# A change to a kernel

A Trainium2 kernel in raw Bass. Each change is traced through the code before it is run; then its result is given, and at the end why.

## The inputs

The reference program's inputs, by name, type and shape:

~~~text
x: float32 [4, 512, 256]
ctx_768: float32 [4, 1601, 192]
L0_attn_Wq: float32 [256, 256]
L0_attn_Wk: float32 [256, 256]
L0_attn_Wv: float32 [256, 256]
L0_attn_Wo: float32 [256, 256]
L0_attn_gamma: float32 [16]
L0_attn_beta: float32 [16]
L0_xattn_Wq: float32 [256, 512]
L0_xattn_Wk: float32 [192, 512]
L0_xattn_Wv: float32 [192, 512]
L0_xattn_Wo: float32 [512, 256]
L0_xattn_bo: float32 [256]
L0_ffn_gate_w: float32 [8, 256]
L0_ffn_w1: float32 [8, 512, 256]
L0_ffn_w2: float32 [8, 256, 512]
L0_ffn_w3: float32 [8, 512, 256]
~~~

## The kernel

This version passes the check below. Parts that the changes do not touch are left out, as marked.

~~~python
import concourse.bass as bass
from concourse import mybir
from contextlib import ExitStack
B, T, D = 4, 512, 256
P = 128
NT = T // P
KC = D // P
SH, SF = 16, 16
L, C = 1601, 192
XH, XD = 8, 64
INNER = XH * XD
E, FF = 8, 512
# ... lines 13 to 15 left out
QUADS = SH // 4
# ... lines 17 to 21 left out
SLOTS_E = B * T
NBLK = TOP * B * T // P + E - 1
NBT = NBLK + 1
EARLY = TOP * (B - 1) * T // P - (E - 1)
# ... lines 26 to 30 left out
def decoder_layer(nc, x, xt, ctxt, wqkv, wo_s, gamma, beta, wq, wk, wv, wo_x, bo, gate, w1, w3, w2, out):
# ... lines 32 to 37 left out
    with ctx:
        def sem(name):
            return ctx.enter_context(nc.semaphore(name))
        def keep(name, shape, dt=f32):
            return ctx.enter_context(nc.sbuf_tensor(name, shape, dt))
        def stage_buffers(stack):
            return lambda name, shape, dt=f32: stack.enter_context(nc.sbuf_tensor(name, shape, dt))
# ... lines 45 to 53 left out
        PS = ctx.enter_context(nc.psum_tensor("PS", [P, 8, 512], f32))
# ... lines 55 to 63 left out
        WSh, WSl = ss("WSh", [P, KC, 4 * D], f32r), ss("WSl", [P, KC, 4 * D], f32r)
        xt_raw = ss("xt_raw", [P, KC, T])
        xt_h, xt_l = ss("xt_h", [P, KC, T], f32r), ss("xt_l", [P, KC, T], f32r)
# ... lines 67 to 72 left out
        Vn = ss("Vn", [P, NT, D])
# ... lines 74 to 77 left out
        qT = ss("qT", [P, 2, 2, T], f32r)
        kT = ss("kT", [P, 2, 4, T], f32r)
        A = ss("A", [P, 8, T])
        VS = ss("VS", [P, NT, SH, 2 * SF])
        osb = ss("osb", [P, 2, T])
# ... lines 83 to 85 left out
        y_h, y_l = ss("y_h", [P, KC, T], f32r), ss("y_l", [P, KC, T], f32r)
# ... lines 87 to 94 left out
        x1_h, x1_l = sxx("x1_h", [P, KC, T], f32r), sxx("x1_l", [P, KC, T], f32r)
# ... lines 96 to 102 left out
        PX = sxx("PX", [P, NP, 2, T])
# ... lines 104 to 108 left out
        QH, QL = sxx("QH", [P, 2, T], f32r), sxx("QL", [P, 2, T], f32r)
        MR = sxx("MR", [P, 2, T], f32r)
        one_row = sxx("one_row", [P, P], f32r)
        sum64 = sxx("sum64", [P, XD])
        acc = sxx("acc", [P, 2, 2, T])
        O_raw = sxx("O_raw", [P, T])
        TR = sxx("TR", [P, 2, T])
# ... lines 116 to 118 left out
        OHL = sxx("OHL", [P, 2, T], f32r)
        O_h, O_l = OHL[:, 0, :], OHL[:, 1, :]
        u32, i32 = mybir.dt.uint32, mybir.dt.int32
        xT = sxx("xT", [P, KC, T])
# ... lines 123 to 183 left out
        Y = nc.dram_tensor("Y", (B * T * TOP, D), f32, kind="Internal").ap()
        def bank(k, n=512, rows=P):
            return PS[0:rows, k, 0:n]
# ... lines 187 to 191 left out
        def split3(pe, o, lh, ll, rh, rl, first, last):
            pe.matmul(o, lh, rh, start=first, stop=False)
            pe.matmul(o, lh, rl, start=False, stop=False)
            return pe.matmul(o, ll, rh, start=False, stop=last)
# ... lines 196 to 205 left out
        v_out, vs_ok = sem("v_out"), sem("vs_ok")
# ... lines 207 to 212 left out
        tq_mm, tk_mm, qT_ok, kT_ok = sem("tq_mm"), sem("tk_mm"), sem("qT_ok"), sem("kT_ok")
        sc_mm, sqr_ok, mask_ok, av_mm = sem("sc_mm"), sem("sqr_ok"), sem("mask_ok"), sem("av_mm")
# ... lines 215 to 322 left out
        PROLOGUE = [("xcopy",), ("ctx", 0), ("xt", 0), ("xt", 1), ("ctx", 1), ("ctx", 2), ("q", 0), ("ctx", 3)]
        for k in range(NB):
            PROLOGUE += [("k", 0, k)] + ([("max", 0, v) for v in range(NT * k - NT, NT * k)] if k >= 1 else [])
        PROLOGUE += [("max", 0, v) for v in range(NMX - NT, NMX)] + [("v", 0), ("mrow", 0)]
        MISC_KINDS = ("xt", "q", "k", "v", "mrow", "total", "wo", "ft", "gate", "ranks", "counts")
        ORDER = [(0, s) for s in PROLOGUE]
        for bb in range(B):
            ORDER += [(bb + d, s) for p in range(PAIRS) for j in range(NL) for d, s in beside(p, j, bb == 0, bb < B - 1)]
        ORDER += [(B - 1, s) for at in sorted(FINISH) for s in FINISH[at]]
        MISC = {bs: n for n, bs in enumerate(bs for bs in ORDER if bs[1][0] in MISC_KINDS)}
        HIGH = {bs: n for n, bs in enumerate(bs for bs in MISC if bs[1][0] in ("xt", "q", "k"))}
        def misc(b, s):
            return MISC[(b, s)]
        def highs(b, s):
            return HIGH[(b, s)]
        def before(b, p):
            return (b, p - 1) if p >= 1 else (b - 1, PAIRS - 1)
        BY_PE = 0
        def last_sums(b, p, t):
            return b == B - 1 and p == PAIRS - 1 and t >= NL - BY_PE
        def added(b, p, t):
            return ADDS * (PAIRS * b + p) + max(t, 1)
        def turn_bank(j):
            return 5 if j == 0 else 4
        BUFFER = (0, 2, 5)
        def score_buffer(u):
            issued = (u - 1) % NL
            return BUFFER[1] if 3 <= issued <= 10 or issued in (1, 12) else BUFFER[0]
        def max_buffer(b, p, v):
            if isinstance(b, int) and b == 0 and p == 0:
                return BUFFER[(v + 1) % 3]
            return BUFFER[2 * (v % 2)]
        USES = [(0, s, max_buffer(0, 0, s[2])) for s in PROLOGUE if s[0] == "max"] + [(0, ("scores", 0), score_buffer(0))]
        for bb in range(B):
            for u in range(U):
                if u + 1 < U or bb < B - 1:
                    USES.append((bb + (u + 1) // U, ("scores", (u + 1) % U), score_buffer((u + 1) % U)))
                USES += [(bb + d, s, max_buffer(bb + d, s[1], s[2])) for d, s in maxima(u // NL, u % NL, bb < B - 1)]
        LAST = {}
        for n, (bb, use, at) in enumerate(USES):
            earlier = [(eb, eu) for eb, eu, ea in USES[:n] if ea == at]
            LAST[(bb, use)] = earlier[-1] if earlier else None
        def buffer_read(eng, b, use):
            last = LAST[(b, use)]
            if last is None:
                return
            lb, lu = last
            if lu[0] == "scores":
                eng.wait_ge(exp_ok, U * lb + lu[1] + 1)
            else:
                eng.wait_ge(mx_ok, NMX * (PAIRS * lb + lu[1]) + lu[2] + 1)
        SLOTS = QUADS * NT
        def alongside(n, b):
            first, more = b == 0, b < B - 1
            rest = {0: [("back", 3), ("quad", 3)], 1: [("yt", 0)], 2: [("yt", 1)], 4: [("out", 0)],
                    5: [("out", 1)], 6: [("stats",)], 7: [("rsqrt",)], 8: [("norm",)]}
            own = {0: [("vs", 3)]}
            for g in range(QUADS - 1):
                if g >= 1:
                    own.setdefault(NT * g - 1, []).extend([("turn q", g + 1, 0), ("turn k", g + 1, 0)])
                own.setdefault(NT * g, []).extend([("turn q", g + 1, 1), ("turn k", g + 1, 1)])
                own.setdefault(NT * g + 6, []).extend([("back", g), ("quad", g)])
            ahead = {9: [("split", 0)], 10: [("split", 1)], 11: [("split", 2)], 12: [("split", 3), ("vs", 0)],
# ... lines 386 to 398 stand in the diff
        FEATURES = ("project qk", "project v", "vcopy", "centre", "square", "variance", "deviation", "normalise", "affine")
        OPENING = [("x",)] + [(kind, 0) for kind in FEATURES[0:5]]
        for i in range(NT):
            OPENING += [(kind, i + 1) for kind in FEATURES[0:5] if i + 1 < NT] + [(kind, i) for kind in FEATURES[5:]] \
                + ([("split", i - 1)] if i >= 1 else [])
        OPENING += [("split", NT - 1)] + [("vs", g) for g in range(3)] \
            + [("turn " + part, g, q) for g, q in ((0, 0), (0, 1), (1, 0)) for part in "qk"]
        CLOSING = [("back", 3), ("quad", 3), ("yt", 0), ("yt", 1), ("out", 0), ("out", 1), ("stats",), ("rsqrt",), ("norm",)]
        def started(b, n, least):
            return n >= least or not (isinstance(b, int) and b == 0)
        block = ctx.enter_context(nc.Block())
        @block.sync
        def _(sp):
            sp.dma_start(raw[:, 0:2, 0:3 * D], wqkv.rearrange("(c p) n -> p c n", p=P)).then_inc(ld_q, 16)
            sp.dma_start(gam[:, :], gamma.partition_broadcast(P)).then_inc(ld_w, 16)
            sp.dma_start(bet[:, :], beta.partition_broadcast(P)).then_inc(ld_w, 16)
            sp.dma_start(raw[:, 0:2, 3 * D:4 * D], wo_s.rearrange("(c p) n -> p c n", p=P)).then_inc(ld_w, 16)
            sp.dma_start(X[:, :, 0:D], x.rearrange("b (i p) d -> p (b i) d", p=P)).then_inc(ld_x, 16)
            sp.dma_start(raw[:, 2, :].rearrange("p (c n) -> p c n", c=KC),
                         wq.rearrange("(c p) n -> p c n", p=P)).then_inc(ld_w2, 16)
            sp.dma_start(raw[:, 3, :].rearrange("p (c n) -> p c n", c=PAIRS),
                         wo_x.rearrange("(c p) n -> p c n", p=P)).then_inc(ld_w2, 16)
            sp.dma_start(bo_t[:, :], bo.partition_broadcast(P)).then_inc(ld_bo, 16)
            sp.wait_ge(w_lo, 2)
            for k, w in ((0, wk), (1, wv)):
                sp.dma_start(raw[:, k, 0:INNER], w[0:P, :]).then_inc(ld_w2, 16)
                for half in range(2):
                    sp.dma_start(raw[64 * half:64 * half + 64, k, INNER:], w[P:C, :]).then_inc(ld_w2, 16)
            with sp.Fori(1, B) as b:
                hold(sp, xt_lo, b)
                sp.dma_start(xt_raw[:, :, :], xt[bass.ds(b, 1)].rearrange("o (c p) t -> p (o c) t", p=P)).then_inc(ld_xt, 16)
            def context_in(b, k):
                if not (isinstance(b, int) and b == 0):
                    hold(sp, c_lo, 8 * b + 2 * k - 2)
                n = BEDGE[k + 1] - BEDGE[k]
                cols = slice(BEDGE[k], BEDGE[k + 1])
                cb = ctxt[bass.ds(b, 1)].rearrange("o c l -> (o c) l")
                sp.dma_start(raw_context(b, k)[:, 0, :], cb[0:P, cols]).then_inc(ld_c[k % 2], 16)
                for half in range(2):
                    sp.dma_start(raw_context(b, k)[64 * half:64 * half + 64, 1, :], cb[P:C, cols]).then_inc(ld_c[k % 2], 16)
            sp.wait_ge(w_lo, 6)
            for k in range(NB):
                context_in(0, k)
            sp.wait_ge(x1_ok, NT * B)
            sp.dma_start(G[:, :, :], gate.rearrange("(c p) e -> p c e", p=P)).then_inc(ld_g, 16)
            with sp.Fori(1, B) as b:
                for k in range(NB):
                    context_in(b, k)
            sp.wait_ge(misc_mm, misc(B - 1, ("mrow", PAIRS - 1)) + 1)
            def load_up(e):
                for m, w in enumerate((w1, w3)):
                    sp.dma_start(W13[:, e, m, :, :], w[e].rearrange("(c p) n -> p c n", p=P)).then_inc(ld_e[e % 2], 16)
            def load_down(e):
                sp.dma_start(W2[:, e, :, :], w2[e].rearrange("(c p) n -> p c n", p=P)).then_inc(ld_d[e % 2], 16)
            load_up(0)
            for e in range(E):
                if e + 1 < E:
                    load_up(e + 1)
                sp.wait_ge(ld_e[e % 2], 32 * (e // 2 + 1))
                sp.nop(nofuse=True).then_inc(w_ok, 1)
            sp.wait_ge(st_mm, U * B)
            load_down(0)
# ... lines 461 to 467 left out
            for h in range(2 * B):
                rows = slice(T * h, T * (h + 1))
                sp.dma_start(yl[:, h // 2, 2 * (h % 2):2 * (h % 2) + 2, :], Y[rows, :].rearrange("(i p k) d -> p i (k d)", p=P, k=TOP))\
# ... lines 471 to 479 left out
        def _(pool):
# ... lines 481 to 490 left out
            def attention(b, more):
                for n in range(SLOTS):
                    for j in range(4):
                        u, c = 4 * n + j, n % NT
                        hold(pool, sqr_ok, 64 * b + u + 1)
                        blk = A[:, u % 8, P * c:P * c + P]
# ... lines 497 to 565 left out
            pool.iota(ramp[:, 1, 0:NBT], pattern=[[P, NBT]], base=0, channel_multiplier=1).then_inc(iota_ok, 1)
            pool.iota(ramp[:, 1, 48:48 + B * NT], pattern=[[TOP * P, B * NT]], base=0, channel_multiplier=TOP).then_inc(iota_ok, 1)
            pool.wait_ge(iota_ok, 3)
            pool.tensor_copy(X[:, :, D:D + 1].rearrange("p t o -> p (t o)"), ramp[:, 1, 48:48 + B * NT]).then_inc(tok_ok, 1)
            pool.tensor_copy(number[:, :], ramp[:, 0, 0:NBT]).then_inc(low_ok, 1)
            pool.tensor_copy(place[:, :], ramp[:, 1, 0:NBT]).then_inc(low_ok, 1)
            pool.iota(ramp[:, 1, 64:64 + NT * E].rearrange("p (i e) -> p i e", e=E), pattern=[[0, NT], [SLOTS_E, E]], base=0,
                      channel_multiplier=0).then_inc(iota_ok, 1)
            pool.iota(ramp[:, 2, :].rearrange("p (e k) -> p e k", e=E), pattern=[[0, E], [P, P // E]], base=0,
                      channel_multiplier=0).then_inc(iota_ok, 1)
            pool.memset(ones[:, :], 1.0).then_inc(low_ok, 1)
            pool.memset(upper[:, :], 1.0).then_inc(low_ok, 1)
            pool.memset(lower[:, :, :], 1.0).then_inc(low_ok, 1)
            pool.memset(upto[:, :, :], 1.0).then_inc(low_ok, 1)
            pool.wait_ge(low_ok, 6)
            pool.affine_select(out=upper[:, :], in_=upper[:, :], compare_op=ALU.is_gt, fill=0.0, base=0,
                               pattern=[[1, P]], channel_multiplier=-1).then_inc(low_ok, 1)
            pool.affine_select(out=lower[:, :, :], in_=lower[:, :, :], compare_op=ALU.is_gt, fill=0.0, base=0,
                               pattern=[[1, E], [-1, E]], channel_multiplier=0).then_inc(low_ok, 1)
            pool.affine_select(out=upto[:, :, :], in_=upto[:, :, :], compare_op=ALU.is_ge, fill=0.0, base=0,
                               pattern=[[1, E], [-1, E]], channel_multiplier=0).then_inc(low_ok, 1)
            pool.wait_ge(iota_ok, 5)
            pool.tensor_copy(region[:, :, :], ramp[:, 1, 64:64 + NT * E].rearrange("p (i e) -> p i e", e=E)).then_inc(low_ok, 1)
            pool.tensor_copy(fills[:, :, :], ramp[:, 2, :].rearrange("p (e k) -> p e k", e=E)).then_inc(low_ok, 1)
            pool.wait_ge(tok_ok, 1)
            pool.wait_ge(ld_z, 16 * (E + 1))
            cross_attention(0, True, True)
            for b in range(1, B - 1):
                cross_attention(b, False, True)
            cross_attention(B - 1, False, False)
            def results_out(j):
                pool.wait_ge(goal_ok, j + 1)
                pool.wait_ge(ys_ok, j + 1)
                pool.indirect_dma_start(Y[:, :], bass.IndirectOffsetOnAxis(ap=goal_u[:, j:j + 1], axis=0), yb[:, j % 3, :], None,
                                        bounds_check=B * T * TOP - 1, oob_is_err=False).then_inc(y_sc[j % 3], 16)
            for j in range(NBLK):
                for s in FINISH.get((j, 0), []):
                    step(B - 1, s)
                if j >= 1:
                    results_out(j - 1)
                for s in FINISH.get((j, 1), []):
                    step(B - 1, s)
            results_out(NBLK - 1)
            for tb in range(B):
                pool.wait_ge(flnv_ok, 2 * tb + 2)
                if tb >= 2:
                    pool.wait_ge(x3_ok, NT * (tb - 1))
                pool.tensor_tensor(ln_r2[:, tb % 2, :], ln_v2[:, tb % 2, :], neg_half[:, 0:NT], ALU.pow).then_inc(flnp_ok, 1)
                pool.wait_ge(flnp_ok, tb + 1)
                pool.tensor_tensor(ln_nb[:, tb % 2, :], ln_nm[:, tb % 2, :], ln_r2[:, tb % 2, :], ALU.mult).then_inc(flnr_ok, 1)
        @block.scalar
        def _(act):
            act.dma_start(xt_raw[:, :, :], xt[0].rearrange("(c p) t -> p c t", p=P)).then_inc(ld_xt, 16)
            act.wait_ge(ld_q, 16)
            act.copy(WSh[:, :, 0:3 * D], raw[:, 0:2, 0:3 * D]).then_inc(w_hi, 1)
            def x_high(t):
                act.wait_ge(ld_xt, 16 * t + 16)
                if t >= 1:
                    act.wait_ge(qk_mm, NT * t)
                    act.wait_ge(v_mm, NT * t)
                act.copy(xt_h[:, :, :], xt_raw[:, :, :]).then_inc(xt_hi, 1)
            def values_copy(t, i):
# ... lines 628 to 634 stand in the diff
                act.wait_ge(cen_ok, NT * t + i + 1)
                act.activation(feat[:, i, :], cen[:, i % 2, :], ACT.Square).then_inc(sq_ok, 1)
            def deviation(t, i):
                act.wait_ge(var_ok, NT * t + i + 1)
                act.activation(g_sd[:, i % 2, :], g_var[:, i % 2, :], ACT.Sqrt).then_inc(sd_ok, 1)
            def high(t, i):
                if started(t, 0, 1):
                    act.wait_ge(tk_mm, 8 * t)
                act.wait_ge(feat_ok, NT * t + i + 1)
                f = feat[:, i, :].rearrange("p (s h f) -> p s h f", s=2, f=SF)
                act.copy(QX[:, i, :, 0:2, :], f[:, 0].unsqueeze(2).broadcast_to([P, SH, 2, SF])).then_inc(hi_ok, 1)
                act.copy(KX[:, i, :, 0:4:2, :], f[:, 1].unsqueeze(2).broadcast_to([P, SH, 2, SF])).then_inc(hi_ok, 1)
            def values_in(t, g):
                act.wait_ge(v_out, NT * t + NT)
                if started(t, 0, 1):
                    act.wait_ge(av_mm, 16 * t - 16 + 4 * g + 4)
                act.copy(VS[:, :, 4 * g:4 * g + 4, 0:SF],
                         Vn[:, :, 4 * SF * g:4 * SF * (g + 1)].rearrange("p i (h f) -> p i h f", f=SF)).then_inc(vs_ok, 1)
            def turn(b, g, q):
                act.wait_ge(tq_mm, 8 * b + 2 * g + q + 1)
                act.copy(qT[:, g % 2, q, :], bank(0)).then_inc(qT_ok, 1)
            def cross_weight_high(n):
                dst = (WKh, WVh, WQh, WOh)[n]
                act.wait_ge(ld_w2, 16 * 8)
                act.copy(dst[:, :, :], raw[:, n, :].rearrange("p (c n) -> p c n", c=dst.shape[1])).then_inc(w_hi, 1)
            def step(b, s):
                kind, i = s[0], s[-1]
                if kind == "x":
                    x_high(b)
                if kind == "vcopy":
                    values_copy(b, i)
                if kind == "square":
                    squares(b, i)
                if kind == "deviation":
                    deviation(b, i)
                if kind == "split":
                    high(b, i)
                if kind == "vs":
                    values_in(b, i)
                if kind == "turn q":
                    turn(b, s[1], s[2])
                if kind == "yt":
                    act.wait_ge(yt_mm, KC * b + i + 1)
                    act.copy(y_h[:, i, :], bank(7)).then_inc(yh_ok, 1)
                if kind == "weights":
                    cross_weight_high(i)
            def squared_scores(b, n):
                for j in range(4):
                    u, c = 4 * n + j, n % NT
# ... lines 684 to 690 stand in the diff
                    if n + 1 < SLOTS:
                        squared_scores(b, n + 1)
                    elif more:
                        squared_scores(b + 1, 0)
                    for d, s in others_first(alongside(n, b)):
                        step(b + d, s)
            for s in OPENING:
                step(0, s)
                if s == ("x",):
                    act.wait_ge(ld_w, 16 * N_LDW)
                    act.copy(WSh[:, :, 3 * D:], raw[:, 0:2, 3 * D:]).then_inc(w_hi, 1)
            flat = XG.rearrange("r c -> (r c)")
            given = x.rearrange("b t d -> (b t d)")
            for k in range(E):
                act.dma_start(flat[B * T * D * k:B * T * D * (k + 1)].rearrange("(p f) -> p f", p=P),
                              given.rearrange("(p f) -> p f", p=P)).then_inc(ld_z, 16)
            left = E * SLOTS_E * RW - E * B * T * D
            act.dma_start(flat[E * B * T * D:].rearrange("(p f) -> p f", p=P),
                          given[0:left].rearrange("(p f) -> p f", p=P)).then_inc(ld_z, 16)
            squared_scores(0, 0)
            step(1, ("x",))
            for b in range(B):
                attention(b, b < B - 1)
            for s in CLOSING:
                step(B - 1, s)
            def context_high(b, k):
                n, lo, hi = BEDGE[k + 1] - BEDGE[k], BEDGE[k], BEDGE[k + 1]
                if started(b, 0, 1):
                    act.wait_ge(ld_c[k % 2], 96 * b + 48 * (k // 2 + 1))
                else:
                    act.wait_ge(ld_c[0], 96)
                    act.wait_ge(ld_c[1], 96)
                if started(b, k, 1):
                    act.wait_ge(c_lo, 8 * b + 2 * k)
                if k == 0 and started(b, 0, 1):
                    act.wait_ge(misc_mm, misc(b - 1, ("k", PAIRS - 1, NB - 1)) + 1)
                act.copy(Ch[:, lo:hi], raw_context(b, k)[:, 0, :]).then_inc(c_hi, 1)
                act.copy(Cc[0:64, lo:hi], raw_context(b, k)[0:64, 1, :]).then_inc(c_hi, 1)
                act.copy(c_tmp[64:P, 0:n], raw_context(b, k)[64:P, 1, :]).then_inc(c_hi, 1)
            def step(b, s):
                kind = s[0]
                if kind == "ctx":
                    context_high(b, s[1])
                if kind == "xcopy":
                    if started(b, 0, 1):
                        act.wait_ge(head_ok, PAIRS * (b - 1) + PAIRS - 2)
                    act.copy(xs[:, :, :], X[:, bass.ds(NT * b, NT), 0:D]).then_inc(xs_ok, 1)
                if kind == "ocopy":
                    p = s[1]
                    act.wait_ge(pv_mm, U * b + NL * (p + 1))
                    if started(b, p, 1):
                        act.wait_ge(ol_ok, PAIRS * b + p)
                    act.copy(O_raw[:, :], bank(4)).then_inc(o_ok, 1)
                if kind == "osplit":
                    p = s[1]
                    act.wait_ge(head_ok, PAIRS * b + p + 1)
                    if started(b, p, 1):
                        pb, pp = before(b, p)
                        act.wait_ge(misc_mm, misc(pb, ("wo", pp, 1)) + 1)
                    act.copy(O_h, O[:, :]).then_inc(oh_ok, 1)
                if kind == "load":
                    block_in(s[1])
# ... lines 753 to 758 left out
                if kind == "ft":
                    act.copy(xT[:, s[1], :], bank(7)).then_inc(misc_ok, 1)
                if kind == "xt":
                    act.copy(x1_h[:, s[1], :], bank(7)).then_inc(misc_hi, 1)
                if kind == "q":
                    act.copy(QH[:, s[1] % 2, :], bank(7)).then_inc(misc_hi, 1)
                if kind == "k":
                    lo, hi = BEDGE[s[2]], BEDGE[s[2] + 1]
                    act.copy(KH[:, s[1] % 2, lo:hi], PS[:, 7, lo - BSTART[s[2]]:hi - BSTART[s[2]]]).then_inc(misc_hi, 1)
                if kind == "v":
                    r = LROWS[s[1]]
                    act.copy(V[0:r, s[1], :], bank(7, rows=r)).then_inc(misc_ok, 1)
                if kind == "mrow":
                    act.activation(MR[:, s[1] % 2, :], bank(7), ACT.Copy, scale=-1.0).then_inc(misc_ok, 1)
                if kind == "total":
                    if started(b, s[1], 1):
                        act.wait_ge(rec_ok, HQ * (PAIRS * b + s[1]))
                    act.copy(total[:, :], bank(7)).then_inc(misc_ok, 1)
# ... lines 777 to 788 left out
            def exponent(b, u):
# ... lines 790 to 796 left out
                act.activation(PX[0:r, u % NP, :, :], PS[0:r, score_buffer(u):score_buffer(u) + 2, :], ACT.Exp, scale=XD ** -0.5)\
# ... lines 798 to 821 left out
            def block_turned(j):
# ... lines 823 to 825 left out
                act.copy(XBT[:, j % 2, :, :], bank(turn_bank(j), KC * P).rearrange("p (c t) -> p c t", c=KC))\
                    .then_inc(xc_ok, 1)
            def silu(j):
# ... lines 829 to 831 left out
                act.activation(gl[:, j % 2, :], bank(j % 2), ACT.Silu).then_inc(silu_ok, 1)
            def hidden_turned(j):
# ... lines 834 to 836 left out
                act.copy(hT[:, j % 2, :, :], bank(5).rearrange("p (f t) -> p f t", f=FC)).then_inc(hc_ok, 1)
# ... lines 838 to 858 left out
        def _(dve):
            dve.memset(VS[:, :, :, SF:], 1.0).then_inc(const_dve, 1)
            dve.memset(as32(kT[64:P, :, 0:4:2, :]), 0.0).then_inc(const_dve, 1)
            dve.memset(as32(kT[0:64, :, 1:4:2, :]), 0.0).then_inc(const_dve, 1)
            dve.wait_ge(w_hi, 1)
            dve.tensor_tensor(WSl[:, :, 0:3 * D], raw[:, 0:2, 0:3 * D], as32(WSh[:, :, 0:3 * D]), ALU.subtract).then_inc(w_lo, 1)
            def x_low(t):
                dve.wait_ge(xt_hi, t + 1)
                dve.tensor_tensor(xt_l[:, :, :], xt_raw[:, :, :], as32(xt_h[:, :, :]), ALU.subtract).then_inc(xt_lo, 1)
# ... lines 868 to 870 left out
            def centre(t, i, wait):
                at = 2 * (NT * t + i)
                v = bank(2).rearrange("p (g f) -> p g f", f=SF)
# ... lines 874 to 880 left out
            def variance(t, i):
# ... lines 882 to 914 left out
            def turn(b, g, q):
                dve.wait_ge(tk_mm, 8 * b + 2 * g + q + 1)
                dve.tensor_copy(kT[0:64, g % 2, 2 * q, :], bank(1, rows=64)).then_inc(kT_ok, 1)
                dve.tensor_copy(kT[64:P, g % 2, 2 * q + 1, :], PS[64:P, 1, :]).then_inc(kT_ok, 1)
            def quad_out(b, g):
# ... lines 920 to 922 left out
                dve.tensor_copy(osb[:, g % 2, :], bank(6)).then_inc(osb_ok, 1)
            def quad_norm(b, g):
                dve.wait_ge(ot_mm, QUADS * b + g + 1)
                at = 2 * (QUADS * b + g)
                o = bank(7).rearrange("p (i j f) -> p i j f", i=NT, j=4)
# ... lines 928 to 956 left out
            def step(b, s):
# ... lines 958 to 960 left out
                if kind == "centre":
                    centre(b, i, started(b, i, 2))
                if kind == "variance":
                    variance(b, i)
# ... lines 965 to 974 left out
                if kind == "yt":
                    dve.wait_ge(yh_ok, KC * b + i + 1)
                    dve.tensor_tensor(y_l[:, i, :], bank(7), as32(y_h[:, i, :]), ALU.subtract).then_inc(yl_ok, 1)
                if kind == "out":
                    xi = X[:, bass.ds(NT * b + 2 * i, 2), 0:D]
                    dve.wait_ge(o_mm, 2 * b + i + 1)
                    dve.tensor_tensor(xi, bank(7).rearrange("p (two d) -> p two d", two=2), xi, ALU.add).then_inc(res_ok, 1)
# ... lines 982 to 987 left out
            def attention(b, more):
                for n in range(SLOTS):
# ... lines 990 to 992 left out
                    for d, s in steps:
                        if s[0] not in LATE + ("variance", "x"):
# ... lines 995 to 998 left out
                    for d, s in steps:
                        if s[0] in ("variance", "x"):
                            step(b + d, s)
            for s in OPENING:
                step(0, s)
                if s == ("affine", 0):
                    dve.wait_ge(w_hi, 2)
                    dve.tensor_tensor(WSl[:, :, 3 * D:], raw[:, 0:2, 3 * D:], as32(WSh[:, :, 3 * D:]), ALU.subtract).then_inc(w_lo, 1)
# ... lines 1007 to 1040 left out
            def head_out(b, p, q):
                t = slice(T // HQ * q, T // HQ * (q + 1))
# ... lines 1043 to 1056 left out
            def choose(b, n):
                own, other = (wide(S8[:, :, :], [P, NT, E, E], axis) for axis in (3, 2))
                if n == 0:
                    dve.wait_ge(misc_mm, misc(b, ("gate",)) + 1)
                    dve.tensor_copy(S8[:, :, :], bank(7, NT * E).rearrange("p (t e) -> p t e", e=E)).then_inc(misc_ok, 1)
# ... lines 1062 to 1091 left out
            def settle(b, n):
# ... lines 1093 to 1095 left out
                if n == 0:
                    dve.wait_ge(misc_mm, misc(b, ("ranks",)) + 1)
                    dve.tensor_tensor(pos[:, :, :], bank(7, NT * E).rearrange("p (t e) -> p t e", e=E), region[:, :, :], ALU.add)\
# ... lines 1099 to 1122 left out
            def plan(b, n):
# ... lines 1124 to 1129 left out
                if n == 0:
                    dve.wait_ge(misc_mm, misc(b, ("counts",)) + 1)
                    dve.tensor_copy(count[:, :], bank(7, E)).then_inc(misc_ok, 1)
# ... lines 1133 to 1185 left out
                if n == 10:
# ... lines 1187 to 1190 left out
                    rt(dve.tensor_scalar(void[:, cols], void[:, cols], 2.0 * B * T * TOP, None, ALU.mult))
            def step(b, s):
# ... lines 1193 to 1207 left out
                if kind == "max":
# ... lines 1209 to 1214 left out
                    dve.tensor_reduce(mxp[:, p % 2, :, v % NT, v // NT:v // NT + 1].rearrange("p a o -> p (a o)"), PS[:, k:k + 2, 0:BW], AX, ALU.max)\
# ... lines 1216 to 1224 left out
                if kind == "xt":
                    dve.tensor_tensor(x1_l[:, s[1], :], bank(7), as32(x1_h[:, s[1], :]), ALU.subtract).then_inc(misc_ok, 1)
                if kind == "q":
                    dve.tensor_tensor(QL[:, s[1] % 2, :], bank(7), as32(QH[:, s[1] % 2, :]), ALU.subtract).then_inc(misc_ok, 1)
                if kind == "k":
                    lo, hi = BEDGE[s[2]], BEDGE[s[2] + 1]
                    dve.tensor_tensor(KL[:, s[1] % 2, lo:hi], PS[:, 7, lo - BSTART[s[2]]:hi - BSTART[s[2]]],
                                      as32(KH[:, s[1] % 2, lo:hi]), ALU.subtract).then_inc(misc_ok, 1)
                if kind == "wo":
# ... lines 1234 to 1239 left out
                    dve.tensor_tensor(xi, bank(7).rearrange("p (two d) -> p two d", two=2), xi, ALU.add).then_inc(misc_ok, 1)
# ... lines 1241 to 1264 left out
            def gated(j):
                dve.wait_ge(silu_ok, j + 1)
                dve.wait_ge(h3_mm, j + 1)
                if j >= 2:
                    dve.wait_ge(hT_mm, j - 1)
                dve.tensor_tensor(hm[:, j % 2, :], bank(2 + j % 2), gl[:, j % 2, :], ALU.mult).then_inc(hm_ok, 1)
            def results(j):
                dve.wait_ge(dn_mm, j + 1)
                if j >= 3:
                    dve.wait_ge(y_sc[j % 3], filled_times(j - 3))
                dve.wait_ge(share_ok, j + 1)
                dve.tensor_scalar(yb[:, j % 3, :], bank(6, D), share[:, j, 0:1], None, ALU.mult).then_inc(ys_ok, 1)
            for j in range(3):
                goal(j)
            for j in range(NBLK):
                for s in FINISH.get((j, 0), []):
                    step(B - 1, s)
                gated(j)
                if j >= 1:
                    results(j - 1)
                if j + 3 < NBLK:
                    goal(j + 3)
                for s in FINISH.get((j, 1), []):
                    step(B - 1, s)
            results(NBLK - 1)
            def combine(h):
                tb, i = h // 2, 2 * (h % 2)
                xi = X[:, NT * tb + i:NT * tb + i + 2, 0:D]
                dve.wait_ge(ld_y[h], 16)
                for k in range(TOP):
                    if k >= 1:
                        dve.wait_ge(acc_ok, TOP * h + k)
                    dve.tensor_tensor(xi, yl[:, tb, i:i + 2, D * k:D * k + D], xi, ALU.add).then_inc(acc_ok, 1)
            def statistics_out(tb):
                dve.wait_ge(acc_ok, 2 * TOP * (tb + 1))
                for i in range(NT):
                    ins = dve.bn_stats(ln_st[:, i, :], X[:, NT * tb + i, 0:D])
                ins.then_inc(fln_ch, 1)
                dve.wait_ge(fln_ch, 2 * tb + 1)
                for i in range(NT):
                    ins = dve.bn_aggr(ln_mv[:, i, :], ln_st[:, i, :])
                ins.then_inc(fln_ch, 1)
                dve.wait_ge(fln_ch, 2 * tb + 2)
                if tb >= 2:
                    dve.wait_ge(flnr_ok, tb - 1)
                dve.tensor_scalar(ln_v2[:, tb % 2, :], ln_mv[:, :, 1], LN_EPS, None, ALU.add).then_inc(flnv_ok, 1)
                dve.tensor_scalar(ln_nm[:, tb % 2, :], ln_mv[:, :, 0], -1.0, None, ALU.mult).then_inc(flnv_ok, 1)
            for tb in range(B):
                combine(2 * tb)
                combine(2 * tb + 1)
                statistics_out(tb)
        @block.tensor
        def _(pe):
            pe.wait_ge(const_pool, 3)
            pe.wait_ge(const_dve, 3)
            pe.wait_ge(w_lo, 1)
            def project_qk(t, i):
                pe.wait_ge(xt_lo, t + 1)
                if started(t, i, 1):
                    pe.wait_ge(cen_ok, NT * t + i)
                rows = slice(P * i, P * i + P)
                for c in range(KC):
                    mm = split3(pe, bank(2), xt_h[:, c, rows], xt_l[:, c, rows], WSh[:, c, 0:2 * D], WSl[:, c, 0:2 * D],
                                c == 0, c == KC - 1)
                mm.then_inc(qk_mm, 1)
# ... lines 1330 to 1338 stand in the diff
                h = 4 * g + 2 * q
                if g == 0:
# ... lines 1341 to 1346 stand in the diff
                mm.then_inc(done, 1)
            def score(b, n, j):
                g, c, u = n // NT, n % NT, 4 * n + j
# ... lines 1350 to 1358 stand in the diff
                if c == 0 and j == 0:
                    pe.wait_ge(vs_ok, QUADS * b + g + 1)
                    if started(b, g, 1):
                        pe.wait_ge(osb_ok, QUADS * b + g)
                pe.wait_ge(mask_ok, 64 * b + u + 1)
                mm = pe.matmul(PS[32 * j:32 * j + 32, 6, P * c:T], VS[:, c, 4 * g + j, :], A[:, u % 8, P * c:T],
                               start=(c == 0), stop=(c == NT - 1))
                if j == 3:
                    mm.then_inc(av_mm, 1)
            def back(b, g):
                pe.wait_ge(osb_ok, QUADS * b + g + 1)
                if g >= 1:
                    pe.wait_ge(y_ok, QUADS * b + g)
                elif started(b, 0, 1):
                    pe.wait_ge(res_ok, 2 * b)
                for i in range(NT):
                    mm = pe.transpose(PS[:, 7, P * i:P * i + P], osb[:, g % 2, P * i:P * i + P], ident[:, :])
                mm.then_inc(ot_mm, 1)
            def step(b, s):
                kind, i = s[0], s[-1]
                if kind == "project qk":
                    project_qk(b, i)
                if kind == "project v":
                    project_v(b, i)
                if kind == "turn q":
                    turn(b, s[1], s[2], QX, 0, tq_mm, qT_ok, 1)
                if kind == "turn k":
                    turn(b, s[1], s[2], KX, 1, tk_mm, kT_ok, 2)
                if kind == "back":
                    back(b, i)
                if kind == "yt":
                    pe.wait_ge(y_ok, QUADS * b + QUADS)
                    if i >= 1:
                        pe.wait_ge(yl_ok, KC * b + i)
                    for t in range(NT):
                        mm = pe.transpose(PS[:, 7, P * t:P * t + P], y[:, t, P * i:P * i + P], ident[:, :])
                    mm.then_inc(yt_mm, 1)
                if kind == "out":
                    pe.wait_ge(yl_ok, KC * b + KC)
                    if i >= 1:
                        pe.wait_ge(res_ok, 2 * b + i)
                    for half in range(2):
                        t = slice(P * (2 * i + half), P * (2 * i + half) + P)
                        for c in range(KC):
                            mm = split3(pe, PS[:, 7, D * half:D * half + D], y_h[:, c, t], y_l[:, c, t],
                                        WSh[:, c, 3 * D:], WSl[:, c, 3 * D:], c == 0, c == KC - 1)
                    mm.then_inc(o_mm, 1)
            PE_STEPS = ("project qk", "project v", "turn q", "turn k", "back", "yt", "out")
            def attention(b, more):
                for n in range(SLOTS):
                    steps = [(d, s) for d, s in alongside(n, b) if s[0] in PE_STEPS]
                    half = (len(steps) + 1) // 2
                    for j in range(4):
                        if n + 1 < SLOTS:
                            score(b, n + 1, j)
                        elif more:
                            score(b + 1, 0, j)
                        if j == 1:
                            for d, s in steps[:half]:
                                step(b + d, s)
                    for j in range(4):
                        value(b, n, j)
# ... lines 1421 to 1431 left out
            def context_product(o, lhs, rhs, first_is_weight):
                ops = []
                for wc, cc in (((0, "h"), Ch), ((0, "h"), Cl), ((0, "l"), Ch), ((1, "h"), Cc), ((1, "l"), Cc)):
                    ops.append((lhs(wc), rhs(cc)) if first_is_weight else (lhs(cc), rhs(wc)))
# ... lines 1436 to 1440 left out
            def row_maxima(b, p, v):
# ... lines 1442 to 1445 left out
                for half, rows in heads(p):
                    mm = pe.matmul(bank(bk + half, BW), QH[rows, p % 2, P * i:P * i + P],
                                   KH[rows, p % 2, BSTART[k]:BSTART[k] + BW], start=True, stop=True)
                mm.then_inc(mx_mm, 1)
            def step(b, s):
# ... lines 1451 to 1457 left out
                bk = bank(7)
# ... lines 1459 to 1462 left out
                if kind == "gate":
                    pe.wait_ge(ld_g, 16)
                    for i in range(NT):
                        for c in range(KC):
                            mm = pe.matmul(PS[:, 7, E * i:E * i + E], xT[:, c, P * i:P * i + P], G[:, c, :], start=(c == 0),
                                           stop=(c == KC - 1))
                if kind == "counts":
                    pe.wait_ge(taken_ok, 2 * b + 2)
                    for e in range(b + 1):
                        mm = pe.matmul(bank(7, E), ones[:, :], tally[:, e, :], start=(e == 0), stop=(e == b))
                if kind == "ranks":
# ... lines 1474 to 1477 left out
                    mm = pe.matmul(bank(7, NT * E), upper[:, :], te, start=True, stop=False)
                    for d in range(1, NT):
                        mm = pe.matmul(PS[:, 7, E * d:NT * E], ones[:, :], te[:, 0:E * (NT - d)], start=False, stop=(b == 0 and d == NT - 1))
                    for e in range(b):
                        mm = pe.matmul(bank(7, NT * E), ones[:, :], tally[:, e, :].unsqueeze(1).broadcast_to([P, NT, E]),
# ... lines 1483 to 1487 left out
                if kind == "q":
                    w = slice(P * s[1], P * s[1] + P)
                    for c in range(KC):
                        mm = split3(pe, bk, WQh[:, c, w], WQl[:, c, w], x1_h[:, c, :], x1_l[:, c, :],
# ... lines 1492 to 1503 left out
                if kind == "mrow":
                    pe.wait_ge(hmax_ok, PAIRS * b + s[1] + 1)
                    for i in range(NT):
                        mm = pe.matmul(PS[:, 7, P * i:P * i + P], mx[:, s[1] % 2, i, :], unit[:, :], start=True, stop=True)
                if kind == "total":
                    by_pe = last_sums(b, s[1], NL - 1)
                    pe.wait_ge(pa_ok, added(b, s[1], NL - 1 - BY_PE if by_pe else NL - 1))
                    for half, rows in heads(s[1]):
                        mm = pe.matmul(PS[rows, 7, :], sum64[:, :], acc[:, s[1] % 2, half, :], start=not by_pe, stop=True)
                if kind == "wo":
                    pe.wait_ge(ol_ok, PAIRS * b + s[1] + 1)
                    for half in range(2):
                        t = slice(P * (2 * s[2] + half), P * (2 * s[2] + half) + P)
                        mm = split3(pe, bk[:, D * half:D * half + D], OHL[:, 0, t], OHL[:, 1, t], WOh[:, s[1], :], WOl[:, s[1], :],
                                    True, True)
                mm.then_inc(misc_mm, 1)
            def scores_t(b, u):
# ... lines 1521 to 1525 left out
                for n, (k_, q_) in enumerate(((KH, QH), (KH, QL), (KL, QH), (one_row, MR))):
                    for half, rows in heads(p):
                        lhs = one_row[rows, 0:r] if k_ is one_row else k_[rows, p % 2, keys]
                        mm = pe.matmul(bank(score_buffer(u) + half, rows=r), lhs, q_[rows, p % 2, :], start=(n == 0), stop=(n == 3))
                mm.then_inc(st_mm, 1)
            def values_t(b, u):
# ... lines 1532 to 1537 left out
                for half, rows in heads(p):
                    mm = pe.matmul(PS[rows, 4, :], V[0:LROWS[j], j, P * p + XD * half:P * p + XD * half + XD],
                                   PX[0:LROWS[j], u % NP, half, :], start=(j == 0), stop=(j == NL - 1))
                mm.then_inc(pv_mm, 1)
                if last_sums(b, p, j):
                    pe.wait_ge(misc_ok, misc(b, ("total", p)))
                    for half, rows in heads(p):
                        pe.matmul(PS[rows, 7, :], sum64[0:LROWS[j], :], PX[0:LROWS[j], u % NP, half, :], start=(j == NL - BY_PE), stop=False)
# ... lines 1546 to 1576 left out
            def block_turn(j):
# ... lines 1578 to 1582 left out
                for c in range(KC):
                    mm = pe.transpose(PS[:, turn_bank(j), P * c:P * c + P], XB[:, j % 3, P * c:P * c + P], ident[:, :])
                mm.then_inc(xt_mm, 1)
            def up(j, m, e):
# ... lines 1587 to 1591 left out
                for c in range(KC):
                    mm = pe.matmul(bank(2 * m + j % 2), XBT[:, j % 2, c, :], W13[:, bass.ds(e, 1), m, c, :].rearrange("p o n -> p (o n)"),
                                   start=(c == 0), stop=(c == KC - 1))
                mm.then_inc((h1_mm, h3_mm)[m], 1)
            def hidden_turn(j):
# ... lines 1597 to 1599 left out
                for f in range(FC):
                    mm = pe.transpose(PS[:, 5, P * f:P * f + P], hm[:, j % 2, P * f:P * f + P], ident[:, :])
                mm.then_inc(hT_mm, 1)
            def down(j, e):
# ... lines 1604 to 1607 left out
                for f in range(FC):
                    mm = pe.matmul(bank(6, D), hT[:, j % 2, f, :],
# ... lines 1610 to 1633 left out
def kernel(**inputs):
# ... lines 1635 to 1639 left out
    lay = {
# ... lines 1641 to 1643 left out
        "wqkv": _np.concatenate([a["L0_attn_Wq"], a["L0_attn_Wk"], a["L0_attn_Wv"]]).T,
        "wo_s": a["L0_attn_Wo"].T,
# ... lines 1646 to 1652 left out
        "gate": a["L0_ffn_gate_w"].T,
# ... lines 1654 to 1659 left out
    for name, v in lay.items():
        v = _np.ascontiguousarray(v)
        arrays[f"in_{name}"] = v
        args.append(nc.dram_tensor(f"in_{name}", v.shape, _mybir.dt.from_np(v.dtype), kind="ExternalInput").ap())
    o = nc.dram_tensor("out_0", (B, T, D), _mybir.dt.float32, kind="ExternalOutput").ap()
# ... lines 1665 to 1667 left out
~~~

## The check

Each version is built for the chip and then run in the instruction-level simulator with its race detector on. The run must end, and the outputs must be finite and agree with the reference within bounds. A version can fail by a data race, a semaphore race, a deadlock, NaN or inf, wrong values, a read of memory that it has not written, or a refusal by the build. The simulator fills memory that was never written with NaN and refuses most reads of bytes that still belong to an earlier tile.

## Change 1, to the kernel above

~~~diff
--- before.py
+++ after.py
@@ -386,13 +386,18 @@
                      13: [("vs", 1), ("turn q", 0, 0), ("turn k", 0, 0)], 14: [("vs", 2), ("turn q", 0, 1), ("turn k", 0, 1)],
                      15: [("turn q", 1, 0), ("turn k", 1, 0)]}
             for i in range(NT):
-                for after, kind in ((0, "project v"), (0, "project qk"), (1, "vcopy"), (1, "centre"), (2, "square"), (2, "variance"),
+                for after, kind in ((0, "project qk"), (1, "centre"), (2, "square"), (2, "variance"),
                                     (3, "deviation"), (4, "affine"), (4, "normalise")):
                     ahead.setdefault(2 * i + after, []).insert(0, (kind, i))
+                ahead.setdefault((1, 2, 5, 6)[i], []).append(("project v", i))
+                ahead.setdefault((1, 2, 5, 6)[i], []).append(("vcopy", i))
             last = {5 + 2 * k: [("weights", k)] for k in range(4)}
             return ([(-1, s) for s in rest.get(n, []) if not first] + [(0, s) for s in own.get(n, [])]
                     + ([(1, s) for s in ahead.get(n, [])] if more else [(0, s) for s in last.get(n, [])])
                     + ([(2, ("x",))] if n == 8 and b + 2 < B else []))
+        SCORE_BANKS = (3, 4, 5)
+        def score_bank(b, u):
+            return SCORE_BANKS[(SLOTS * 4 * b + u) % 3]
         LATE = ("turn q", "turn k", "back", "quad", "yt", "out")
         def others_first(steps):
             return [ds for ds in steps if ds[1][0] not in LATE] + [ds for ds in steps if ds[1][0] in LATE]
@@ -628,7 +633,7 @@
                 act.wait_ge(v_mm, NT * t + i + 1)
                 if t >= 1:
                     act.wait_ge(vs_ok, QUADS * t)
-                act.copy(Vn[:, i, :], bank(3, D)).then_inc(v_out, 1)
+                act.copy(Vn[:, i, :], bank(0, D)).then_inc(v_out, 1)
             def squares(t, i):
                 if t >= 1:
                     act.wait_ge(lo_ok, 8 * t)
@@ -684,7 +689,7 @@
                     act.wait_ge(sc_mm, 64 * b + u + 1)
                     if started(b, u, 8):
                         act.wait_ge(av_mm, 16 * b + (u - 8) // 4 + 1)
-                    act.activation(A[:, u % 8, P * c:T], PS[:, 4 + u % 2, P * c:T], ACT.Square,
+                    act.activation(A[:, u % 8, P * c:T], PS[:, score_bank(b, u), P * c:T], ACT.Square,
                                    scale=0.25).then_inc(sqr_ok, 1)
             def attention(b, more):
                 for n in range(SLOTS):
@@ -1330,9 +1335,11 @@
             def project_v(t, i):
                 if started(t, i, 1):
                     pe.wait_ge(v_out, NT * t + i)
+                if t >= 1:
+                    pe.wait_ge(qT_ok, 8 * (t - 1) + (4 if i < 2 else 6))
                 rows = slice(P * i, P * i + P)
                 for c in range(KC):
-                    mm = split3(pe, bank(3, D), xt_h[:, c, rows], xt_l[:, c, rows], WSh[:, c, 2 * D:3 * D],
+                    mm = split3(pe, bank(0, D), xt_h[:, c, rows], xt_l[:, c, rows], WSh[:, c, 2 * D:3 * D],
                                 WSl[:, c, 2 * D:3 * D], c == 0, c == KC - 1)
                 mm.then_inc(v_mm, 1)
             def turn(b, g, q, src, bk, done, free, per):
@@ -1341,6 +1348,9 @@
                     pe.wait_ge(lo_ok, 8 * b + 8)
                 if started(b, 2 * g + q, 1):
                     pe.wait_ge(free, per * (8 * b + 2 * g + q))
+                if done is tq_mm:
+                    taken_by = NT * b + NT if g < 2 or b == B - 1 else NT * (b + 1) + (2 if g == 2 else NT)
+                    pe.wait_ge(v_out, taken_by)
                 for i in range(NT):
                     mm = pe.transpose(PS[:, bk, P * i:P * i + P],
                                       as32(src[:, i, h:h + 2, :, :]).rearrange("p h s f -> p (h s f)"), ident[:, :])
@@ -1350,9 +1360,9 @@
                 if c == 0 and j == 0:
                     pe.wait_ge(qT_ok, 8 * b + 2 * g + 2)
                     pe.wait_ge(kT_ok, 16 * b + 4 * g + 4)
-                if started(b, u, 2):
-                    pe.wait_ge(sqr_ok, 64 * b + u - 1)
-                pe.matmul(PS[:, 4 + u % 2, P * c:T], kT[:, g % 2, j, P * c:P * c + P],
+                if started(b, u, 3):
+                    pe.wait_ge(sqr_ok, 64 * b + u - 2)
+                pe.matmul(PS[:, score_bank(b, u), P * c:T], kT[:, g % 2, j, P * c:P * c + P],
                           qT[:, g % 2, j // 2, P * c:T], start=True, stop=True).then_inc(sc_mm, 1)
             def value(b, n, j):
                 g, c, u = n // NT, n % NT, 4 * n + j
~~~

### Trace

**Step 1. Hunks in order.**
- `alongside`: `project v` and `vcopy` leave the (2i, 2i+1) schedule and are appended at slots 1, 2, 5, 6 for i = 0..3. `score_bank` is added, with banks 3, 4, 5 by (64b+u)%3.
- `values_copy`: ACT reads bank 0 instead of bank 3.
- `squared_scores`: ACT reads `score_bank(b, u)` instead of 4 + u%2.
- `project_v`: writes bank 0 and gains a wait on `qT_ok`.
- `turn`: for `tq_mm` only, gains a wait on `v_out`.
- `score`: the lag wait goes from two to three, and the write goes to `score_bank`.

**Step 2. Score rotation.** Is a score bank overwritten before ACT has read it? SLOTS = 4·4 = 16, so the global index is s = 64b+u, and s uses bank 3 + s%3.
- Score u waits `sqr_ok >= 64b+u-2`, so squares up to s-3 are complete, and s-3 is the last user of that bank.
- First trips: u = 0, 1, 2 take banks 3, 4, 5 with no wait; u=3 waits 1.
- Batch edge: b=1, u=0 has s=64, bank 4, wait 62, covering squares 0..61. Score 61 used bank 4 (61%3=1). The modulo runs across the batch, so 64 not being divisible by 3 does no harm.
- Last: s=255, bank 3, wait 253, which covers 252, bank 3.

ACT reads with the same function and arguments; `squared_scores(b + 1, 0)` matches PE's `score(b + 1, 0, j)`. PE and ACT are never on one bank together.

**Step 3. Is `score_bank` given an integer?** A tuple index needs a Python int. ACT runs `for b in range(B)`. PE's outer loop is left out, but its `attention` calls `alongside(n, b)`, which tests `b + 2 < B` and `b == 0` in Python. The printed lines show nothing that passes a register.

**Step 4. New order on PE.** Bank 0 now has two writers, `turn q` and `project v`. From `own` and `ahead`, the PE order in batch b, with t=b+1, is:
- n=0: turn q(1,1) of b.
- n=1: v0 of t. n=2: v1.
- n=3: turn q(2,0). n=4: turn q(2,1).
- n=5: v2. n=6: v3.
- n=7: turn q(3,0). n=8: turn q(3,1).
- n=13, 14, 15: turn q(0,0), (0,1), (1,0) of t.

**Step 5. Turn before v.** Does v0 wait for ACT's copy of turn (1,1)? ACT's `turn` increments `qT_ok` once per (g,q), eight per batch. Turn (1,1) is the fourth, so its copy raises the count to 8b+4. `project_v` waits 8(t-1)+4 = 8b+4 for i<2. For i=2,3 it waits 8b+6, which follows (2,1). With b=0 these are 4 and 6; with b=2, 20 and 22. Exact in each case. For t=0 no turn has yet been issued in OPENING.

**Step 6. v before turn.** Turn q(2,·) of b<3 waits `v_out` 4(b+1)+2, so v0 and v1 are copied. Turn (3,·) waits 4(b+1)+4, all four. For g<2 it waits 4b+4, the batch's own four, issued a batch earlier or in OPENING. At b=3 nothing is ahead, and 4b+4=16 is the final total. Between successive v's, `v_out >= NT * t + i` remains; between successive turns, `free` on `qT_ok` remains. Each adjacent pair on bank 0 is therefore ordered by a completion count.

**Step 7. Does a new wait close a cycle?** ACT per slot n does squares for n+1, then non-LATE steps, then LATE ones.
- v0 at n=1 waits for ACT's LATE turn (1,1) at n=0. ACT gets there after squares u=4..7, whose scores PE issued at n=0, and after `vs 3`, which waits `av_mm` 16b, from the previous batch.
- ACT `vcopy 0` at n=1 stands before LATE `yt 0`. Does PE need `yt 0` copied before it issues v0? At n=1 PE's steps are [yt 0, v0]; the first `yt` has no `yl_ok` wait. Scores 8..11 wait for squares up to 8, which need `av_mm` 16b+1 from value(0). PE reaches v0.
- n=2: PE has [yt 1, qk 1, v1]. yt 1 waits for n=1 work of ACT and DVE, and qk 1 waits `cen_ok` from centre 0 at n=1. ACT's `square 0` precedes `vcopy 1` and needs that centre.
- n=3: turn q(2,0) may come midway through scores 16..19. It needs `vcopy 1`, in ACT's n=2, after squares 12..15, whose scores are already issued.
- n=5: v2 needs the (2,1) copy in ACT's n=4. PE issued that turn at n=4.
- n=7: turn q(3,0) needs `vcopy 3` in ACT's n=6, after `square 2`, whose centre 2 is at n=5.

Each wait points to an earlier slot of the other engine. The left-out PE lines place the second half of `steps`; either side of the values leaves this so. No cycle is found.

**Step 8. Inputs kept alive long enough?** v3 now issues at n=6 and reads `xt_h`/`xt_l`. The next `x_high`, at n=8 for t=b+2, waits `v_mm >= 4t`, which includes v3; `x_low` follows through `xt_hi`. v0 has no `xt_lo` wait of its own, but project qk 0 at n=0, earlier on PE, waits `xt_lo` t+1. `Vn` is overwritten at n=1 behind `vs_ok >= 4t`, reached by `vs 3` at n=0, and `vs 0` at n=12 waits `v_out` 4t+4. All inputs hold.

**Step 9. Handover to cross-attention.** The first maxima take banks 2-3, 5-6 and 0-1 with no wait (`last is None`). Bank 3 now ends with score 255 rather than v. Is ACT's read over? `value` waits `mask_ok` 64b+u+1, and Pool holds on `sqr_ok` for that u, so PE's last values follow square 255. Bank 0's last reader is a turn copy, waited for through `qT_ok` by the g=3 scores. Closed.

**Step 10. Operands and counts.** `bank(0, D)` is 256 fp32 columns, within one bank. The Trainium skill's PSUM page says a first matmul's `first_mm` clears the whole 2 KiB bank's bits on the quadrants it writes. That matters only for groups open together: a v group closes before any turn, and scores are single matmuls. `qT_ok` and `v_out` are each raised by in-order ACT copies alone, so no wait can be met by another increment.

**Step 11. Weighing.** No fault was found. The riskiest new access is project v into bank 0 after a turn, closed by `pe.wait_ge(qT_ok, 8 * (t - 1) + (4 if i < 2 else 6))`, with `pe.wait_ge(v_out, taken_by)` closing the opposite direction. The residual risk lies in the left-out PE loop and DVE ordering. The forecast is that it passes.

Verdict before the run: it passes the check (chance of passing: 90 in 100).

### Result

The version passed the check. It also gave the right result on a Trainium2 chip.

## Why change 1 passed

A near version deadlocked:

~~~text
DeadlockException: Deadlock detected!
simulate(): machine quiescent with 43 timeline(s) still parked — deadlock:
  core 0 I-2205: parked on SemWait { wait: SyncWait { sync_type: semaphore, id: 134, ant_name: Some("sc_mm"), wait_mode: sem_ge_imm, wait_value: Some(19), wait_reg: None }, receive_overhead_ns: 4 }
  core 0 I-313: parked on SemWait { wait: SyncWait { sync_type: semaphore, id: 135, ant_name: Some("sqr_ok"), wait_mode: sem_ge_imm, wait_value: Some(19), wait_reg: None }, receive_overhead_ns: 8 }
[cut]
~~~

From that version to this one:

~~~diff
--- before.py
+++ after.py
@@ -391,5 +391,5 @@
                     ahead.setdefault(2 * i + after, []).insert(0, (kind, i))
                 ahead.setdefault((1, 2, 5, 6)[i], []).append(("project v", i))
-                ahead.setdefault((2, 3, 6, 7)[i], []).insert(0, ("vcopy", i))
+                ahead.setdefault((1, 2, 5, 6)[i], []).append(("vcopy", i))
             last = {5 + 2 * k: [("weights", k)] for k in range(4)}
             return ([(-1, s) for s in rest.get(n, []) if not first] + [(0, s) for s in own.get(n, [])]
~~~

The place most easily broken is the new `v_out` wait in `turn`. It keeps a turn off bank 0 until ACT has copied the v product there, but it sits in the middle of a score slot. For g == 2 in batch 0 it asks for 4·1 + 2 = 6, so `vcopy` 1 of batch 1 must be done.

PE at n=3 issues scores 16 and 17, then at `if j == 1:` the first half of its steps. The two steps there are turn q and turn k of quad 2, so turn q(2,0) comes before scores 18 and 19.

In the near version `vcopy` 1 stood in slot 3. ACT first runs `squared_scores(b, n + 1)`, squares 16 to 19. Square 18 needs `sc_mm` 19, from a score queued behind the turn. That matches I-2205, parked on `sc_mm` at 19. The `sqr_ok` wait at 19 fits Pool's hold for u=18, likely. The PE wait is not in the printed part, so its place in the cycle is likely.

Here `ahead.setdefault((1, 2, 5, 6)[i], []).append(("vcopy", i))` puts `vcopy` 1 in slot 2, behind squares 12 to 15 only. Likewise `vcopy` 3 is in slot 6, before turn q(3,0) in slot 7. The rule comes from the code's in-order streams and the message.

The trace in hindsight. Step 7 decided it: its n=3 line names the mid-score turn and `vcopy` 1 in slot 2, the very edge the near version broke. It closes too widely with "Each wait points to an earlier slot of the other engine". That holds for the added `qT_ok` and `v_out` waits, but `vcopy` waits on `v_mm` from `project v` of its own slot (1, 2, 5, 6), and squares wait on scores of their own slot.

Step 7's PE lists for n=1 and n=2 hold only for batches 1 and 2. In batch 0 `if not first` drops `yt`, so v0 stands alone at n=1 and is issued mid-score; its `qT_ok` wait still points to slot 0, so the conclusion stands. No other false step was found. Steps 3, 7 and 11 leaned on left-out PE lines, and step 9 on the unprinted `mask_ok` increment. The pass settles the doubt about the PE loop and DVE ordering for the simulator. The separate chip run gave the right result.

To carry over. When a new wait is put on a step issued midway through a batch of scores, check that the copy it waits for is not queued, on the other engine, behind squares of the scores that the step itself holds back.
